# A change to a kernel

A Trainium2 kernel in Tile for eight cores. Each change is traced through the code before it is run; then its result is given, and at the end why.

## The inputs

From the reference program:

~~~python
kernel_name = 'mk_adj_resnorm_d4_adj_r2_aa1e63'
~~~

The reference program's inputs, by name, type and shape, before any split over the cores:

~~~text
x: bfloat16 [2048, 256]
adj: bfloat16 [2048, 2048]
L0_gnn_W: bfloat16 [8, 256, 32]
L0_gnn_b: bfloat16 [8, 32]
L1_gnn_W: bfloat16 [256, 1024]
L1_gnn_a: bfloat16 [4, 512, 1]
L2_gnn_W1: bfloat16 [512, 256]
L2_gnn_b1: bfloat16 [256]
L2_gnn_W2: bfloat16 [512, 256]
L2_gnn_b2: bfloat16 [256]
L3_gnn_W: bfloat16 [256, 256]
~~~

## The kernel

This version passes the check below.

~~~python
from contextlib import contextmanager
import concourse.bass as bass
from concourse import mybir
from concourse.libnrt import ArmIdentity
from concourse.masks import make_identity
from concourse.replica_groups import get_dma_mask_from_physical
BF = mybir.dt.bfloat16
F32 = mybir.dt.float32
ACTF = mybir.ActivationFunctionType
ALU = mybir.AluOpType
ENG = mybir.EngineType
CL = 20.0
LEAD = 2
DVE_TT = (15,)
WM = (15, 0, 4, 13)
def input_shard_spec():
    return {"adj": (("core_a", "core_b", "hbm"), None)}
def rank_address(arm, rank):
    logical = arm.logical - arm.logical % 8 + rank
    return next(ArmIdentity(k, n=128).pa for k in range(128) if ArmIdentity(k, n=128).logical == logical)
def kernel(tc, ins, outs):
    nc = tc.nc
    out = outs[0]
    groups = [list(range(8))]
    x, adj = ins["x"], ins["adj"]
    W0, b0 = ins["L0_gnn_W"], ins["L0_gnn_b"]
    W1, a1 = ins["L1_gnn_W"], ins["L1_gnn_a"]
    W2a, b2a, W2b, b2b = ins["L2_gnn_W1"], ins["L2_gnn_b1"], ins["L2_gnn_W2"], ins["L2_gnn_b2"]
    W3 = ins["L3_gnn_W"]
    with tc.sbuf_pool(name="sb", bufs=1) as sb, tc.sbuf_pool(name="wk", bufs=2) as wk, \
            tc.psum_pool(name="ps", bufs=1) as ps, \
            tc.manual_schedule(engines={ENG.PE, ENG.DVE, ENG.Activation, ENG.Pool}):
        def bank_a(shape, dt=F32):
            return ps.tile(shape, dt, name="pa", tag="a", bufs=4)
        def bank_t(shape, dt=BF):
            return ps.tile(shape, dt, name="pt", tag="t", bufs=2)
        def bank_y(shape=(128, 256)):
            return ps.tile(list(shape), F32, name="py", tag="y", bufs=2)
        a16 = sb.tile([16, 128], BF, name="a16")
        W1_sb = [sb.tile([128, 1024], BF, name=f"W1_sb{k}") for k in range(2)]
        adj_sb = [sb.tile([128, 2, 512], BF, name=f"adj_sb{g}") for g in range(4)]
        x_all = [sb.tile([128, 2, 2, 256], BF, name=f"x_all{g}") for g in range(4)]
        x_own = sb.tile([128, 2, 256], BF, name="x_own")
        W0_sb = [sb.tile([128, 8, 32], BF, name=f"W0_sb{k}") for k in range(2)]
        bias = sb.tile([128, 3, 256], BF, name="bias")
        nc.gpsimd.memset(bias[:], 0.0)
        W2a_sb = sb.tile([128, 4, 256], BF, name="W2a_sb")
        W2b_sb = sb.tile([128, 4, 256], BF, name="W2b_sb")
        W3_sb = sb.tile([128, 2, 256], BF, name="W3_sb")
        adjv = adj[:, :].rearrange("(p b) j -> p b j", b=2)
        xv = x[:, :].rearrange("(r p f) d -> p r f d", r=8, p=128)
        nc.sync.dma_start(out=a16[:], in_=a1[:, :, :].flatten().rearrange("(q d) -> q d", d=128))
        pid = nc.sync.partition_id()
        for g in range(4):
            nc.sync.dma_start(out=adj_sb[g][:], in_=adjv[:, :, g * 512:(g + 1) * 512])
        for g in range(4):
            if g == 2:
                for kc in range(2):
                    nc.sync.dma_start(out=W1_sb[kc][:], in_=W1[kc * 128:(kc + 1) * 128, :])
            if g == 3:
                for kc in range(2):
                    nc.sync.dma_start(out=W0_sb[kc][:], in_=W0[:, kc * 128:(kc + 1) * 128, :].rearrange("h k e -> k h e"))
            nc.sync.dma_start(out=x_all[g][:], in_=xv[:, 2 * g:2 * g + 2])
            if g == 0:
                for n, bsrc in enumerate((b0[:, :].flatten(), b2a[:], b2b[:])):
                    nc.sync.dma_start(out=bias[0:1, n], in_=bsrc.unsqueeze(0))
        nc.sync.dma_start(out=x_own[:], in_=x[bass.ds(pid * 256, 256), :].rearrange("(p f) d -> p f d", f=2))
        nc.scalar.preload_act_table_set("natural_log_exp_and_others")
        ident = sb.tile([128, 128], BF, name="ident")
        make_identity(nc, ident[:])
        junk = sb.tile([128, 512], BF, name="junk")
        nc.vector.memset(junk[:], 0.0)
        ones = sb.tile([128, 128], BF, name="ones")
        nc.vector.memset(ones[:], 1.0)
        eps = sb.tile([128, 1], F32, name="eps")
        nc.vector.memset(eps[:], 1e-5)
        nm256 = sb.tile([128, 128], BF, name="nm256")
        nc.vector.memset(nm256[:], -1.0 / 256)
        one1 = sb.tile([128, 1], F32, name="one1")
        nc.vector.memset(one1[:], 1.0)
        identp = sb.tile([128, 2, 256], BF, name="identp")
        nc.gpsimd.memset(identp[:], 0.0)
        for b in range(2):
            nc.gpsimd.tensor_copy(identp[:, b, b * 128:(b + 1) * 128], ident[:])
        X1 = [sb.tile([128, 142], F32, name=f"X1own{b}") for b in range(2)]
        X1b = [X1[b][:].bitcast(BF) for b in range(2)]
        x1 = [X1b[b][:, 0:256] for b in range(2)]
        E1f = [sb.tile([128, 8, 142], F32, name=f"E1_{b}") for b in range(2)]
        E1 = [E1f[b][:].bitcast(BF) for b in range(2)]
        XH = sb.tile([128, 3, 2, 131], F32, name="XH")
        XHb = XH[:].bitcast(BF)
        EH32 = [None] + [sb.tile([128, 8, 2, 131], F32, name=f"EH{h}") for h in range(1, 4)]
        EH = [None] + [EH32[h][:].bitcast(BF) for h in range(1, 4)]
        nc.gpsimd.memset(XHb[:, :, :, 256:258], 0.0)
        for b in range(2):
            nc.gpsimd.memset(X1[b][:], 0.0)
            nc.gpsimd.memset(X1b[b][:, 256:257], 4.0)
        e2_own = sb.tile([128, 2, 256], BF, name="e2_own")
        e3_own = sb.tile([128, 2, 256], BF, name="e3_own")
        e4_own = sb.tile([128, 2, 256], BF, name="e4_own")
        o_own = sb.tile([128, 2, 256], BF, name="o_own")
        E2 = [sb.tile([128, 8, 256], BF, name=f"E2_{b}") for b in range(2)]
        E3 = [sb.tile([128, 8, 256], BF, name=f"E3_{b}") for b in range(2)]
        E4 = [sb.tile([128, 8, 256], BF, name=f"E4_{b}") for b in range(2)]
        EO = [sb.tile([128, 8, 256], BF, name=f"EO_{b}") for b in range(2)]
        for b in range(2):
            nc.gpsimd.memset(EO[b][:], 0.0)
        adjT = sb.tile([128, 16, 2, 128], BF, name="adjT")
        eaT = [[sb.tile([128, 4, 256], BF, name=f"eaT{f}_{q}") for q in range(2)] for f in range(2)]
        def warm(n, width=256, early=False):
            pt = bank_y() if early else bank_t([128, 512], F32)
            for _ in range(n):
                nc.tensor.matmul(pt[:, 0:width], lhsT=junk[:, 0:128], rhs=junk[:, 0:width], start=True, stop=True)
        def agg_mm(accs, src, n, c, extra):
            for dc in range(2):
                nc.tensor.matmul(accs[dc][:], lhsT=src[:, dc * 128:(dc + 1) * 128],
                                 rhs=adjT[:, c].rearrange("p a i -> p (a i)"),
                                 start=(n == 0 and not extra), stop=(n == 15))
        def evac_agg(accs):
            res = wk.tile([128, 2, 256], BF, name="aggT0", bufs=1)
            nc.scalar.copy(res[:, 0], accs[0][:])
            nc.vector.tensor_copy(res[:, 1], accs[1][:])
            return res
        def agg_half(accs, E, f, b, first, rows=range(8)):
            for r in rows:
                for dc in range(2):
                    nc.tensor.matmul(accs[b][dc][:], lhsT=E[f][:, r, dc * 128:(dc + 1) * 128], rhs=adjT[:, 2 * r + f, b],
                                     start=(first and f == 0 and r == 0), stop=(f == 1 and r == 7))
        def stats(src):
            st = wk.tile([128, 6], F32, name="st", bufs=4)
            mv = wk.tile([128, 2], F32, name="mv", bufs=4)
            nc.vector.bn_stats(st[:], src)
            nc.vector.bn_aggr(mv[:], st[:])
            return mv
        def rsq(mv, scale=1.0, bias=None):
            rs = wk.tile([128, 1], F32, name="rs", bufs=4)
            nc.scalar.activation(rs[:], mv[:, 1:2], ACTF.Abs_reciprocal_sqrt, scale=scale, bias=eps[:] if bias is None else bias)
            return rs
        def ln_apply(dst, src, mv, rs):
            nc.vector.tensor_scalar(dst, src, mv[:, 0:1], rs[:], ALU.subtract, ALU.mult)
        def transpose_own(dst, src, b):
            pt = bank_t([128, 2, 128])
            for dc in range(2):
                nc.tensor.transpose(pt[:, dc], src[:, b, dc * 128:(dc + 1) * 128], ident[:])
            nc.vector.tensor_copy(dst[:, :, b * 128:(b + 1) * 128], pt[:])
        def adj_tr(g):
            pt = bank_t([128, 4, 2, 128])
            for c in range(4):
                r, f = (4 * g + c) // 2, c % 2
                for b in range(2):
                    nc.tensor.transpose(pt[:, c, b], adj_sb[g][:, b, (r % 2) * 256 + f:(r % 2) * 256 + 256:2], ident[:])
            nc.vector.tensor_copy(adjT[:, 4 * g:4 * g + 4], pt[:])
            for f in range(2):
                nc.scalar.activation(eaT[f][g // 2][:, 2 * (g % 2):2 * (g % 2) + 2],
                                     adjT[:, 4 * g + f:4 * g + 4:2].rearrange("p r a i -> p r (a i)"), ACTF.Exp)
        accs = [bank_a([128, 256]) for _ in range(2)]
        def agg0(g):
            for c in range(4 * g, 4 * g + 4):
                agg_mm(accs, x_all[g][:, (c // 2) % 2, c % 2], c, c, False)
        warm(12, early=True)
        for g in range(4):
            adj_tr(g)
            if g < 2:
                warm(2, early=True)
        aT = sb.tile([128, 16], BF, name="aT")
        bT = sb.tile([128, 2], F32, name="bT")
        pt = bank_t([128, 16])
        nc.tensor.transpose(pt[:], a16[:], ident[0:16, 0:16])
        nc.vector.tensor_copy(aT[:], pt[:])
        agg0(0)
        pt = bank_t([128, 2, 128])
        for dc in range(2):
            nc.tensor.transpose(pt[:, dc], bias[:, 0, dc * 128:(dc + 1) * 128], ident[:])
        nc.vector.tensor_copy(bT[:], pt[:, :, 0])
        agg0(1)
        W1T = sb.tile([128, 2, 8, 128], BF, name="W1T")
        for kc in range(2):
            pt = bank_t([128, 8, 128])
            for q in range(8):
                nc.tensor.transpose(pt[:, q], W1_sb[kc][:, q * 128:(q + 1) * 128], ident[:])
            (nc.vector.tensor_copy if kc else nc.scalar.copy)(W1T[:, kc], pt[:])
        pw = bank_a([128, 2, 4, 2])
        pm = bank_t([128, 8], F32)
        Wa = sb.tile([128, 2, 8], BF, name="Wa")
        Wac = sb.tile([128, 2, 8], BF, name="Wac")
        def wa_mm():
            for kc in range(2):
                for h in range(4):
                    for dc in range(2):
                        nc.tensor.matmul(pw[:, kc, h], lhsT=W1T[:, kc, 2 * h + dc],
                                         rhs=aT[:, 4 * h + dc:4 * h + 4:2], start=(dc == 0), stop=(dc == 1))
            nc.vector.tensor_copy(Wa[:].rearrange("p c (s h) -> p c s h", s=2), pw[:].rearrange("p c h s -> p c s h"))
        W0f = [W0_sb[kc][:].rearrange("p h e -> p (h e)") for kc in range(2)]
        W0T = sb.tile([128, 2, 2, 128], BF, name="W0T")
        Wz = sb.tile([128, 2, 8], BF, name="Wz")
        xbT = sb.tile([128, 2, 256], BF, name="xbT")
        agg0(2)
        wa_mm()
        pt = bank_t([128, 2, 2, 128])
        for kc in range(2):
            for dc in range(2):
                nc.tensor.transpose(pt[:, dc, kc], W0f[kc][:, dc * 128:(dc + 1) * 128], ident[:])
        nc.scalar.copy(W0T[:], pt[:])
        for kc in range(2):
            nc.tensor.matmul(pm[:], lhsT=nm256[:], rhs=Wa[:, kc], start=(kc == 0), stop=(kc == 1))
        for kc in range(2):
            nc.vector.tensor_tensor(Wac[:, kc], Wa[:, kc], pm[:], ALU.add)
        agg0(3)
        aggT = evac_agg(accs)
        pz = bank_a([128, 2, 8])
        for kc in range(2):
            for dc in range(2):
                nc.tensor.matmul(pz[:, kc], lhsT=W0T[:, dc, kc], rhs=Wac[:, dc], start=(dc == 0), stop=(dc == 1))
        ptx = bank_t([128, 2, 2, 128])
        for dc in range(2):
            for b in range(2):
                nc.tensor.transpose(ptx[:, dc, b], x_own[:, b, dc * 128:(dc + 1) * 128], ident[:])
        nc.vector.tensor_copy(Wz[:], pz[:])
        for dc in range(2):
            nc.scalar.activation(xbT[:, dc], ptx[:, dc].rearrange("p b i -> p (b i)"), ACTF.Identity, bias=bT[:, dc:dc + 1])
        ys = [bank_y() for _ in range(2)]
        for b in range(2):
            nc.tensor.matmul(ys[b][:], lhsT=ident[:], rhs=x_own[:, b], start=True, stop=False)
            nc.tensor.matmul(ys[b][:], lhsT=ones[:], rhs=bias[:, 0], start=False, stop=False)
            for kc in range(2):
                nc.tensor.matmul(ys[b][:], lhsT=aggT[:, kc, b * 128:(b + 1) * 128], rhs=W0f[kc], start=False, stop=(kc == 1))
        psd = bank_a([128, 2, 8])
        for b in range(2):
            rows = slice(b * 128, (b + 1) * 128)
            for kc in range(2):
                nc.tensor.matmul(psd[:, b], lhsT=aggT[:, kc, rows], rhs=Wz[:, kc], start=(kc == 0), stop=False)
            for dc in range(2):
                nc.tensor.matmul(psd[:, b], lhsT=xbT[:, dc, rows], rhs=Wac[:, dc], start=False, stop=(dc == 1))
        sdc = sb.tile([128, 2, 8], F32, name="sdc")
        sdr = [X1[b][:, 130:138] for b in range(2)]
        vp = [X1[b][:, 138:142] for b in range(2)]
        shl = sb.tile([128, 2, 2, 4], BF, name="shl")
        x1T = sb.tile([128, 2, 256], BF, name="x1T")
        r_bc = sb.tile([128, 4, 256], BF, name="r_bc")
        s_bc = sb.tile([128, 4, 256], F32, name="s_bc")
        dl = sb.tile([128, 2, 8], F32, name="dl")
        dl01 = sb.tile([128, 2, 8], F32, name="dl01")
        nmr = sb.tile([128, 1], F32, name="nmr")
        with tc.collective(replica_groups=groups, shared_outs=[t[:] for t in (*E1f, *EH32[1:])], sems=5) as cc:
            def send(k, dst, src):
                inc = cc.remote_dma_broadcast_einops(dst, src, remote_sem=cc.sems[k], repeat="R p f -> S p R f")
                cc.wait_inc(cc.sems[k], inc, acquire=[dst])
            stt = []
            for b in range(2):
                st = wk.tile([128, 6], F32, name="st", bufs=4)
                mv = wk.tile([128, 2], F32, name="mv", bufs=4)
                nc.vector.bn_stats(st[:], ys[b][:])
                nc.vector.bn_aggr(mv[:], st[:])
                stt.append([mv, wk.tile([128, 1], F32, name="lv", bufs=4), wk.tile([128, 1], F32, name="rs", bufs=4)])
            def rstd(b):
                mv, lv, rs = stt[b]
                nc.scalar.activation(lv[:], mv[:, 1:2], ACTF.Ln, bias=eps[:])
                nc.scalar.activation(rs[:], lv[:], ACTF.Exp, scale=-0.5)
            rstd(0)
            rstd(1)
            def x1_apply(b):
                mv, lv, rs = stt[b]
                if b == 0:
                    nc.vector.tensor_scalar(x1[0], ys[0][:], mv[:, 0:1], rs[:], ALU.subtract, ALU.mult)
                else:
                    nc.scalar.activation(x1[1], ys[1][:], ACTF.Identity, bias=nmr[:], scale=rs[:])
            for b in range(2):
                mv, lv, rs = stt[b]
                nc.vector.tensor_scalar(sdr[b], psd[:, b], rs[:], None, ALU.mult)
                if b == 1:
                    nc.vector.tensor_scalar(nmr[:], mv[:, 0:1], rs[:], -1.0, ALU.mult, ALU.mult)
                nc.vector.tensor_scalar(sdc[:, b], sdr[b], CL, -CL, ALU.min, ALU.max)
                nc.scalar.activation(X1[b][:, 129:130], sdc[:, b, 4:5], ACTF.Exp)
                nc.scalar.activation(vp[b], sdc[:, b, 4:8], ACTF.Exp, scale=0.01)
                x1_apply(b)
                send(b, E1f[b][:], X1[b][:])
            nc.vector.tensor_copy(shl[:, :, 0], sdc[:, :, 0:4])
            nc.vector.tensor_tensor(shl[:, :, 1], sdc[:, :, 0:4], shl[:, :, 0], ALU.subtract)
            warm(16)
            def s_rows(hp):
                pr = bank_y((128, 2, 256)) if hp else bank_a([128, 2, 256])
                for hh in range(2):
                    for b in range(2):
                        for lo in range(2):
                            nc.tensor.matmul(pr[:, hh, b * 128:(b + 1) * 128],
                                             lhsT=shl[:, b, lo, 2 * hp + hh:2 * hp + hh + 1].to_broadcast([128, 128]),
                                             rhs=ident[:], start=(lo == 0), stop=(lo == 1))
                nc.scalar.activation(r_bc[:, 2 * hp:2 * hp + 2], pr[:], ACTF.Exp, scale=0.99)
                return pr
            def head_rows(h):
                for b in range(2):
                    ph = bank_y() if h > 1 else bank_a([128, 256])
                    for dc in range(2):
                        nc.tensor.matmul(ph[:], lhsT=x1T[:, dc, b * 128:(b + 1) * 128],
                                         rhs=W1_sb[dc][:, h * 256:(h + 1) * 256], start=(dc == 0), stop=(dc == 1))
                    nc.scalar.activation(XHb[:, h - 1, b, 0:256], ph[:], ACTF.Copy, scale=vp[b][:, h:h + 1])
                send(1 + h, EH32[h][:].rearrange("p r f c -> p r (f c)"), XH[:, h - 1].rearrange("p f c -> p (f c)"))
            pr = s_rows(0)
            for b in range(2):
                pt = bank_t([128, 2, 128])
                for dc in range(2):
                    nc.tensor.transpose(pt[:, dc], x1[b][:, dc * 128:(dc + 1) * 128], ident[:])
                nc.vector.tensor_copy(x1T[:, :, b * 128:(b + 1) * 128], pt[:])
            for b in range(2):
                nc.vector.tensor_copy(XH[:, :, b, 130:131], sdc[:, b, 5:8].unsqueeze(2))
                nc.vector.tensor_scalar(XHb[:, :, b, 256:257], vp[b][:, 1:4].unsqueeze(2), 4.0, None, ALU.mult)
                nc.scalar.activation(XH[:, :, b, 129:130], sdc[:, b, 5:8].unsqueeze(2), ACTF.Exp, scale=0.99)
            head_rows(1)
            y1 = []
            y1p = sb.tile([128, 2, 256], F32, name="y1p")
            def y1_init():
                for b in range(2):
                    y1.append(bank_y())
                    nc.tensor.matmul(y1[b][:], lhsT=ident[:], rhs=x1[b], start=True, stop=False)
            Ps, pos, atts = {}, {}, {}
            def produce(t):
                h, g = t // 4, t % 4
                f, r0 = g // 2, (4 * g) % 8
                if t in (0, 2):
                    nc.vector.tensor_scalar(dl[:, f], E1f[f][:, :, 134], CL, -CL, ALU.min, ALU.max)
                    nc.vector.tensor_scalar(dl01[:, f], dl[:, f], 0.01, None, ALU.mult)
                P = Ps[t] = wk.tile([128, 4, 256], BF, name="P", bufs=8)
                for k in (1, 2, 3, 0):
                    r = r0 + k
                    if k == 1:
                        tmp = wk.tile([128, 256], F32, name="tmp", bufs=4)
                        if h == 0:
                            nc.scalar.activation(tmp[:], pr[:, 0] if t < 2 else s_bc[:, h], ACTF.Relu, bias=dl[:, f, r:r + 1])
                            nc.scalar.activation(P[:, k], tmp[:], ACTF.Exp, scale=0.99, bias=dl01[:, f, r:r + 1])
                        else:
                            nc.scalar.activation(tmp[:], s_bc[:, h], ACTF.Relu, bias=EH32[h][:, r, f, 130:131])
                            nc.scalar.activation(P[:, k], tmp[:], ACTF.Exp, scale=0.99)
                    elif h == 0:
                        (nc.gpsimd if (t, k) == (0, 0) else nc.vector).tensor_scalar(P[:, k], r_bc[:, h], E1f[f][:, r, 129:130], E1f[f][:, r, 138:139], ALU.mult, ALU.max)
                    else:
                        nc.vector.tensor_scalar(P[:, k], r_bc[:, h], EH32[h][:, r, f, 129:130], 1.0, ALU.mult, ALU.max)
                    if k == 3:
                        nc.vector.tensor_tensor(P[:, 2:4], P[:, 2:4], eaT[f][r0 // 4][:, 2:4], ALU.mult)
                eng = nc.vector if t in DVE_TT else nc.gpsimd
                eng.tensor_tensor(P[:, 0:2], P[:, 0:2], eaT[f][r0 // 4][:, 0:2], ALU.mult)
            def mm_units(units):
                for b in range(2):
                    for t, k in units:
                        att_mm(t, k, b)
            def att_mm(t, k, b):
                h, g = t // 4, t % 4
                f, r0 = g // 2, (4 * g) % 8
                if h not in pos:
                    pos[h] = [bank_a([128, 257]) for _ in range(2)]
                nc.tensor.matmul(pos[h][b][:], lhsT=Ps[t][:, k, b * 128:(b + 1) * 128],
                                 rhs=E1[f][:, r0 + k, 0:257] if h == 0 else EH[h][:, r0 + k, f, 0:257],
                                 start=(g == 0 and k == 2), stop=(g == 3 and k == 1))
            def recip(h, b):
                rz = wk.tile([128, 1], F32, name="rz", bufs=4)
                nc.vector.reciprocal(rz[:], pos[h][b][:, 256:257])
                return rz
            def epilogue(h):
                att = atts[h] = wk.tile([128, 2, 256], BF, name="att")
                for b in range(2):
                    rz = recip(h, b)
                    nc.scalar.activation(att[:, b], pos[h][b][:, 0:256], ACTF.Copy, scale=rz[:])
            def tail_tr():
                att = atts[0]
                attT = atts["T"] = wk.tile([128, 2, 2, 128], BF, name="attT", bufs=1)
                pt = bank_t([128, 2, 2, 128])
                for b in range(2):
                    for dc in range(2):
                        nc.tensor.transpose(pt[:, b, dc], att[:, b, dc * 128:(dc + 1) * 128], ident[:])
                nc.scalar.copy(attT[:], pt[:])
            def tail_mm(h):
                for b in range(2):
                    if h == 0:
                        for dc in range(2):
                            nc.tensor.matmul(y1[b][:], lhsT=atts["T"][:, b, dc], rhs=W1_sb[dc][:, 0:256], start=False, stop=False)
                    else:
                        nc.tensor.matmul(y1[b][:], lhsT=ident[:], rhs=atts[h][:, b], start=False, stop=(h == 2))
            for t in range(16 + LEAD):
                if t == 2:
                    nc.scalar.copy(s_bc[:, 0:2], pr[:])
                    head_rows(2)
                if t == 4:
                    pr1 = s_rows(1)
                    nc.scalar.copy(s_bc[:, 2:4], pr1[:])
                if t == 6:
                    head_rows(3)
                if t < 16:
                    produce(t)
                if t == 5:
                    for wt, src in ((W2a_sb, W2a), (W2b_sb, W2b), (W3_sb, W3)):
                        nc.gpsimd.memset(wt[:, 0, 0:2], 0.0)
                        nc.sync.dma_start(out=wt[:], in_=src[:, :].rearrange("(c k) n -> k c n", k=128))
                if t == 15:
                    nc.scalar.preload_act_table_set("abs_reciprocal_sqrt_and_small")
                c = t - LEAD
                if c >= 0:
                    if c == 15:
                        tail_mm(2)
                        mm_units([(15, 2), (15, 3), (14, 0), (14, 1), (15, 0), (15, 1)])
                    else:
                        mm_units([(c, 2), (c, 3)])
                        if c > 0:
                            mm_units([(c - 1, 0), (c - 1, 1)])
                    if c in (4, 8, 13):
                        epilogue(c // 4 - 1)
                    if c == 7:
                        tail_tr()
                    if c == 9:
                        y1_init()
                        tail_mm(0)
                    if c == 11:
                        tail_mm(1)
        y1f = sb.tile([128, 2, 256], F32, name="y1f")
        mvs, rss = [None] * 2, [None] * 2
        for b in range(2):
            nc.scalar.copy(y1p[:, b], y1[b][:])
        def last_head(b):
            rz = recip(3, b)
            nc.vector.scalar_tensor_tensor(y1f[:, b], pos[3][b][:, 0:256], rz[:], y1p[:, b], ALU.mult, ALU.add)
        def nbias(mv, rs):
            nb = wk.tile([128, 1], F32, name="nb", bufs=4)
            nc.vector.tensor_scalar(nb[:], mv[:, 0:1], rs[:], -1.0, ALU.mult, ALU.mult)
            return nb
        def own_T(dst, src, b):
            pt = bank_t([128, 2, 128])
            for dc in range(2):
                nc.tensor.transpose(pt[:, dc], src[:, b, dc * 128:(dc + 1) * 128], ident[:])
            nc.scalar.copy(dst[:, :, b * 128:(b + 1) * 128], pt[:])
        @contextmanager
        def exchange(Es, own):
            with tc.collective(replica_groups=groups, shared_outs=[o[:] for o in Es], sems=len(Es)) as cc:
                def send(b):
                    inc = cc.remote_dma_broadcast_einops(Es[b][:], own[:, b], remote_sem=cc.sems[b], repeat="R p f -> S p R f")
                    cc.wait_inc(cc.sems[b], inc, acquire=[Es[b][:]])
                yield send
        x2T = sb.tile([128, 2, 256], BF, name="x2T")
        hT = sb.tile([128, 2, 256], BF, name="hT")
        xh = sb.tile([128, 2, 256], F32, name="xh")
        y3 = sb.tile([128, 2, 256], F32, name="y3")
        x3s = sb.tile([128, 2, 256], F32, name="x3s")
        y4 = sb.tile([128, 2, 256], F32, name="y4")
        with exchange(E2, e2_own) as send:
            warm(WM[0])
            dg = bank_t([128, 2], F32)
            for b in range(2):
                for c in range(16):
                    nc.tensor.matmul(dg[:, b:b + 1], lhsT=adjT[:, c, b], rhs=ones[:, 0:1], start=(c == 0), stop=(c == 15))
            last_head(0)
            mvs[0] = stats(y1f[:, 0])
            rss[0] = rsq(mvs[0])
            ln_apply(e2_own[:, 0], y1f[:, 0], mvs[0], rss[0])
            send(0)
            last_head(1)
            mvs[1] = stats(y1f[:, 1])
            rss[1] = rsq(mvs[1])
            ln_apply(e2_own[:, 1], y1f[:, 1], mvs[1], rss[1])
            send(1)
        deg1 = sb.tile([128, 2], F32, name="deg1")
        epsd = sb.tile([128, 2], F32, name="epsd")
        sqd = sb.tile([128, 2], F32, name="sqd")
        nc.vector.tensor_scalar(deg1[:], dg[:], 1.0, None, ALU.add)
        nc.vector.tensor_scalar(epsd[:], deg1[:], 1e-5, None, ALU.mult)
        nc.scalar.activation(sqd[:], deg1[:], ACTF.Abs_reciprocal_sqrt)
        nc.vector.tensor_tensor(sqd[:], sqd[:], deg1[:], ALU.mult)
        def conv(E, own, ownT, W, nb, warms, after, act_evac=False, after2=None):
            accs = [[bank_a([128, 128]) for _ in range(2)] for _ in range(2)]
            ys = [bank_y() for _ in range(2)]
            own_T(ownT, own, 0)
            warm(warms)
            def fin(b):
                res = wk.tile([128, 2, 128], BF, name="aggT")
                nc.scalar.copy(res[:, 0], accs[b][0][:])
                (nc.scalar.copy if act_evac and b else nc.vector.tensor_copy)(res[:, 1], accs[b][1][:])
                for dc in range(2):
                    nc.tensor.matmul(ys[b][:], lhsT=res[:, dc], rhs=W[:, 2 + dc], start=False, stop=(dc == 1))
            agg_half(accs, E, 0, 0, True)
            own_T(ownT, own, 1)
            for b in range(2):
                nc.tensor.matmul(ys[b][:], lhsT=ones[:], rhs=bias[:, nb], start=True, stop=False)
                for dc in range(2):
                    nc.tensor.matmul(ys[b][:], lhsT=ownT[:, dc, b * 128:(b + 1) * 128], rhs=W[:, dc], start=False, stop=False)
            agg_half(accs, E, 0, 1, True)
            agg_half(accs, E, 1, 0, True)
            agg_half(accs, E, 1, 1, True, range(4))
            fin(0)
            after(0, ys[0])
            agg_half(accs, E, 1, 1, True, range(4, 8))
            fin(1)
            if after2:
                after2(0)
            after(1, ys[1])
            if after2:
                after2(1)
        with exchange(E3, e3_own) as send:
            def after(b, y):
                if b == 0:
                    nc.scalar.activation(e3_own[:, b], y[:], ACTF.Relu)
                else:
                    nc.vector.tensor_scalar(e3_own[:, b], y[:], 0.0, None, ALU.max)
                send(b)
            conv(E2, e2_own, x2T, W2a_sb, 1, WM[1], after)
        for b in range(2):
            nc.vector.tensor_tensor(xh[:, b], e3_own[:, b], e2_own[:, b], ALU.add)
        with exchange(E4, e4_own) as send:
            def after(b, y):
                nc.vector.scalar_tensor_tensor(y3[:, b], y[:], 0.0, xh[:, b], ALU.max, ALU.add)
                mvs[b] = stats(y3[:, b])
            def after2(b):
                ln_apply(e4_own[:, b], y3[:, b], mvs[b], rsq(mvs[b], scale=deg1[:, b:b + 1], bias=epsd[:, b:b + 1]))
                send(b)
            conv(E3, e3_own, hT, W2b_sb, 2, WM[2], after, True, after2)
        for b in range(2):
            rx = wk.tile([128, 1], F32, name="rx")
            nc.vector.tensor_tensor(rx[:], rsq(mvs[b])[:], sqd[:, b:b + 1], ALU.mult)
            ln_apply(x3s[:, b], y3[:, b], mvs[b], rx)
        accs = [[bank_a([128, 128]) for _ in range(2)] for _ in range(2)]
        def own4(b):
            for dc in range(2):
                nc.tensor.matmul(accs[b][dc][:], lhsT=e4_own[:, b, dc * 128:(dc + 1) * 128], rhs=ident[:], start=True, stop=False)
        warm(WM[3])
        own4(0)
        ov = out[:, :].rearrange("(r p f) d -> p r f d", r=8, p=128)
        pieces = [(0, 0, 64), (0, 64, 128), (1, 0, 64), (1, 64, 128)]
        with tc.collective(replica_groups=groups, shared_outs=[o[:] for o in EO], sems=4) as cc:
            def to_root(b):
                for arm in tc.SwitchCoreId([ENG.Pool, ENG.SP], n=128):
                    r, root = arm.logical % 8, rank_address(arm, 0)
                    if r == 0 and b == 0:
                        cc.wait_entry_barrier(synchronizes=[EO[b][:]])
                    for k, (bb, lo, hi) in enumerate(pieces):
                        if bb != b:
                            continue
                        if r:
                            cc.remote_dma(EO[b][lo:hi, r], o_own[lo:hi, b], remote_sem=cc.sems[k], pid=root.pnc, routing_id=root.rid,
                                          dma_engine_mask=get_dma_mask_from_physical(arm.pa.phys, root.phys))
                        else:
                            inc = sum(get_dma_mask_from_physical(rank_address(arm, q).phys, root.phys).bit_count() for q in range(1, 8))
                            cc.wait_inc(cc.sems[k], inc, acquire=[EO[b][lo:hi]])
                            if lo == 0:
                                nc.sync.dma_start(out=ov[:, 0, b], in_=o_own[:, b])
                            nc.sync.dma_start(out=ov[lo:hi, 1:8, b], in_=EO[b][lo:hi, 1:8])
            def fin4(b):
                res = wk.tile([128, 2, 128], BF, name="aggT")
                nc.scalar.copy(res[:, 0], accs[b][0][:])
                (nc.scalar.copy if b else nc.vector.tensor_copy)(res[:, 1], accs[b][1][:])
                y = bank_y()
                for dc in range(2):
                    nc.tensor.matmul(y[:], lhsT=res[:, dc], rhs=W3_sb[:, dc], start=(dc == 0), stop=(dc == 1))
                return y
            def stat4(b, y):
                nc.vector.scalar_tensor_tensor(y4[:, b], y[:], 0.0, x3s[:, b], ALU.max, ALU.add)
                mvs[b] = stats(y4[:, b])
            def out4(b):
                ln_apply(o_own[:, b], y4[:, b], mvs[b], rsq(mvs[b], bias=epsd[:, b:b + 1]))
                to_root(b)
            agg_half(accs, E4, 0, 0, False)
            own4(1)
            agg_half(accs, E4, 0, 1, False)
            agg_half(accs, E4, 1, 0, False)
            agg_half(accs, E4, 1, 1, False, range(4))
            stat4(0, fin4(0))
            agg_half(accs, E4, 1, 1, False, range(4, 8))
            y = fin4(1)
            out4(0)
            stat4(1, y)
            out4(1)
~~~

## The check

Each version is built for the chip and then run in the instruction-level simulator with its race detector on. The run must end, and the outputs must be finite and agree with the reference within bounds. A version can fail by a data race, a semaphore race, a deadlock, NaN or inf, wrong values, a read of memory that it has not written, or a refusal by the build. The simulator fills memory that was never written with NaN and refuses most reads of bytes that still belong to an earlier tile. Tile gives a tile its slot at its first write; tiles of one tag take their slots in the order in which the code first writes them, while other ready work may be reordered; a deadlock over slots is found when the kernel is built.

## Change 1, to the kernel above

~~~diff
--- before.py
+++ after.py
@@ -6,6 +6,7 @@
 from concourse.replica_groups import get_dma_mask_from_physical
 BF = mybir.dt.bfloat16
 F32 = mybir.dt.float32
+I32 = mybir.dt.int32
 ACTF = mybir.ActivationFunctionType
 ALU = mybir.AluOpType
 ENG = mybir.EngineType
@@ -78,6 +79,8 @@
         nc.vector.memset(nm256[:], -1.0 / 256)
         one1 = sb.tile([128, 1], F32, name="one1")
         nc.vector.memset(one1[:], 1.0)
+        identf = sb.tile([128, 128], F32, name="identf")
+        nc.gpsimd.tensor_copy(identf[:], ident[:])
         identp = sb.tile([128, 2, 256], BF, name="identp")
         nc.gpsimd.memset(identp[:], 0.0)
         for b in range(2):
@@ -274,9 +277,13 @@
                 nc.scalar.activation(vp[b], sdc[:, b, 4:8], ACTF.Exp, scale=0.01)
                 x1_apply(b)
                 send(b, E1f[b][:], X1[b][:])
+            pe = bank_t([128, 256], F32)
             nc.vector.tensor_copy(shl[:, :, 0], sdc[:, :, 0:4])
             nc.vector.tensor_tensor(shl[:, :, 1], sdc[:, :, 0:4], shl[:, :, 0], ALU.subtract)
-            warm(16)
+            for n in range(16):
+                nc.tensor.matmul(pe[:], lhsT=ones[:], rhs=eaT[n % 2][n // 8][:, (n // 2) % 4], start=(n == 0), stop=(n == 15))
+            lnE = sb.tile([128, 256], F32, name="lnE")
+            nc.scalar.activation(lnE[:], pe[:], ACTF.Ln)
             def s_rows(hp):
                 pr = bank_y((128, 2, 256)) if hp else bank_a([128, 2, 256])
                 for hh in range(2):
@@ -313,6 +320,9 @@
                     y1.append(bank_y())
                     nc.tensor.matmul(y1[b][:], lhsT=ident[:], rhs=x1[b], start=True, stop=False)
             Ps, pos, atts = {}, {}, {}
+            big = sb.tile([128, 3], F32, name="big")
+            small = sb.tile([128, 3], BF, name="small")
+            flag = sb.tile([128, 1], I32, name="flag")
             def produce(t):
                 h, g = t // 4, t % 4
                 f, r0 = g // 2, (4 * g) % 8
@@ -389,6 +399,15 @@
                     for wt, src in ((W2a_sb, W2a), (W2b_sb, W2b), (W3_sb, W3)):
                         nc.gpsimd.memset(wt[:, 0, 0:2], 0.0)
                         nc.sync.dma_start(out=wt[:], in_=src[:, :].rearrange("(c k) n -> k c n", k=128))
+                if t == 16:
+                    for f in range(2):
+                        nc.vector.tensor_reduce(big[:, f:f + 1], E1f[f][:, :, 130:138], mybir.AxisListType.XY, ALU.max, apply_absolute_value=True)
+                    nc.vector.tensor_reduce(big[:, 2:3], lnE[:], mybir.AxisListType.X, ALU.max, apply_absolute_value=True)
+                    nc.vector.tensor_scalar(small[:], big[:], CL, None, ALU.is_le)
+                    pc = bank_t([128, 1], F32)
+                    for k in range(3):
+                        nc.tensor.matmul(pc[:], lhsT=ones[:], rhs=small[:, k:k + 1], start=(k == 0), stop=(k == 2))
+                    nc.vector.tensor_scalar(flag[:], pc[:], 384.0, None, ALU.is_lt)
                 if t == 15:
                     nc.scalar.preload_act_table_set("abs_reciprocal_sqrt_and_small")
                 c = t - LEAD
@@ -409,7 +428,52 @@
                         tail_mm(0)
                     if c == 11:
                         tail_mm(1)
+        unsafe = nc.values_load(flag[0:1, 0:1], engines=[ENG.PE, ENG.DVE, ENG.Activation], min_val=0, max_val=1)
+        fT = sb.tile([128, 16, 128], F32, name="fT")
+        fC = sb.tile([128, 16, 128], F32, name="fC")
+        fP = sb.tile([128, 16, 128], BF, name="fP")
+        fPT = sb.tile([128, 16, 128], BF, name="fPT")
+        fA = sb.tile([128, 256], BF, name="fA")
+        fAT = sb.tile([128, 2, 128], BF, name="fAT")
+        fm = sb.tile([128, 2], F32, name="fm")
+        def true_max(b):
+            nc.vector.tensor_copy(y1f[:, b], x1[b])
+            for h in range(4):
+                for n in range(16):
+                    r, f = n // 2, n % 2
+                    pd = bank_y((128, 128))
+                    nc.tensor.matmul(pd[:], lhsT=E1f[f][:, r, 134 + h:135 + h].to_broadcast([128, 128]), rhs=identf[:], start=True, stop=True)
+                    nc.vector.tensor_scalar(fT[:, n], pd[:], sdr[b][:, h:h + 1], None, ALU.add)
+                    nc.vector.tensor_scalar(fC[:, n], pd[:], CL, -CL, ALU.min, ALU.max)
+                    nc.vector.scalar_tensor_tensor(fT[:, n], fT[:, n], 0.01, fT[:, n], ALU.mult, ALU.max)
+                    nc.vector.tensor_tensor(fT[:, n], fT[:, n], adj_sb[r // 2][:, b, (r % 2) * 256 + f:(r % 2) * 256 + 256:2], ALU.add)
+                nc.vector.tensor_reduce(fm[:, 0:1], fT[:].rearrange("p n j -> p (n j)"), mybir.AxisListType.X, ALU.max)
+                nc.vector.tensor_scalar(fT[:], fT[:], fm[:, 0:1], None, ALU.subtract)
+                if h:
+                    nc.vector.scalar_tensor_tensor(fT[:], fC[:], -0.01, fT[:], ALU.mult, ALU.add)
+                nc.scalar.activation(fP[:], fT[:], ACTF.Exp)
+                acc = bank_a([128, 257])
+                for n in range(16):
+                    pt = bank_t([128, 128])
+                    nc.tensor.transpose(pt[:], fP[:, n], ident[:])
+                    nc.vector.tensor_copy(fPT[:, n], pt[:])
+                    nc.tensor.matmul(acc[:], lhsT=fPT[:, n], rhs=EH[h][:, n // 2, n % 2, 0:257] if h else E1[n % 2][:, n // 2, 0:257],
+                                     start=(n == 0), stop=(n == 15))
+                nc.vector.reciprocal(fm[:, 1:2], acc[:, 256:257])
+                if h:
+                    nc.vector.scalar_tensor_tensor(y1f[:, b], acc[:, 0:256], fm[:, 1:2], y1f[:, b], ALU.mult, ALU.add)
+                else:
+                    nc.vector.tensor_scalar(fA[:], acc[:, 0:256], fm[:, 1:2], None, ALU.mult)
+                    pt = bank_t([128, 2, 128])
+                    for dc in range(2):
+                        nc.tensor.transpose(pt[:, dc], fA[:, dc * 128:(dc + 1) * 128], ident[:])
+                    nc.vector.tensor_copy(fAT[:], pt[:])
+                    acc = bank_a([128, 256])
+                    for dc in range(2):
+                        nc.tensor.matmul(acc[:], lhsT=fAT[:, dc], rhs=W1_sb[dc][:, 0:256], start=(dc == 0), stop=(dc == 1))
+                    nc.vector.tensor_tensor(y1f[:, b], acc[:], y1f[:, b], ALU.add)
         y1f = sb.tile([128, 2, 256], F32, name="y1f")
+        deg1 = sb.tile([128, 2], F32, name="deg1")
         mvs, rss = [None] * 2, [None] * 2
         for b in range(2):
             nc.scalar.copy(y1p[:, b], y1[b][:])
@@ -444,20 +508,23 @@
             for b in range(2):
                 for c in range(16):
                     nc.tensor.matmul(dg[:, b:b + 1], lhsT=adjT[:, c, b], rhs=ones[:, 0:1], start=(c == 0), stop=(c == 15))
+            nc.vector.tensor_scalar(deg1[:], dg[:], 1.0, None, ALU.add)
             last_head(0)
+            with tc.If(unsafe != 0):
+                true_max(0)
             mvs[0] = stats(y1f[:, 0])
             rss[0] = rsq(mvs[0])
             ln_apply(e2_own[:, 0], y1f[:, 0], mvs[0], rss[0])
             send(0)
             last_head(1)
+            with tc.If(unsafe != 0):
+                true_max(1)
             mvs[1] = stats(y1f[:, 1])
             rss[1] = rsq(mvs[1])
             ln_apply(e2_own[:, 1], y1f[:, 1], mvs[1], rss[1])
             send(1)
-        deg1 = sb.tile([128, 2], F32, name="deg1")
         epsd = sb.tile([128, 2], F32, name="epsd")
         sqd = sb.tile([128, 2], F32, name="sqd")
-        nc.vector.tensor_scalar(deg1[:], dg[:], 1.0, None, ALU.add)
         nc.vector.tensor_scalar(epsd[:], deg1[:], 1e-5, None, ALU.mult)
         nc.scalar.activation(sqd[:], deg1[:], ACTF.Abs_reciprocal_sqrt)
         nc.vector.tensor_tensor(sqd[:], sqd[:], deg1[:], ALU.mult)
~~~

### Trace

1. The hunks, in order.
 - `I32` is named.
 - `identf` [128,128] F32 is copied from `ident` on Pool.
 - `pe`, a tag "t" tile, takes the place of `warm(16)`. It gets 16 matmuls over `eaT`, and `Ln` writes `lnE`.
 - `big`, `small` and `flag` are declared.
 - At t == 16 three reductions, a compare, `pc` (tag "t") and a second compare into `flag` are added.
 - `values_load` puts `flag` in registers of PE, DVE and Activation. Seven scratch tiles and `true_max` follow (tags y, t, a).
 - `deg1` is written earlier.
 - Two `tc.If` blocks call `true_max`.

2. `identf`: `nc.gpsimd.tensor_copy(identf[:], ident[:])` reads the tile that `make_identity` filled on the preceding line group. Both sides are SBUF, so Pool is legal. A dependency on `ident` is tracked by Tile. Closed.

3. `pe`: does the loop cover all sixteen column chunks once?
 - n=0 gives `eaT[0][0][:,0]`, n=7 gives `eaT[1][0][:,3]`, n=8 gives `eaT[0][1][:,0]`, n=15 gives `eaT[1][1][:,3]`.
 - Each slice is [128,256], all written by `adj_tr`.
 - `start` is set only at n=0 and `stop` at 15, in a tile of 1024 bytes, one bank.
 - The result on every partition is the sum of 2048 exponentials, and its logarithm is finite and normally near 8.

4. Slots of tag "t" (two). `pe` is first written by PE after the `psd` work and released by `nc.scalar.activation(lnE[:], pe[:], ACTF.Ln)`. The next users are the two transposes of `x1`, copied out by DVE. Can Activation wait on PE work behind those transposes? Before `Ln`, Activation has only `rstd`, the exponentials and `x1_apply`, which need `ys` and `psd`, both written earlier on PE. No cycle.

5. Table set for `Ln`: `natural_log_exp_and_others` is preloaded, and the Trainium skill's ScalarE page lists both exp and ln in it. The removed `warm(16)` wrote only scratch that nothing reads, so no wait of meaning goes with it.

6. The check at t == 16.
 - `E1f[f][:, :, 130:138]` is [128,8,8]. Columns 130 to 137 are `sdr`, sent with `X1`, and both halves were acquired through `cc.wait_inc`; `produce` already read them.
 - `lnE` was written in step 3.
 - `big` columns 0, 1 and 2 are all written before `small` reads the tile.
 - `small` holds 0 or 1 in BF16, exact; it is a compare output, not an accumulated sum.
 - `pc` sums 128 partitions three times, so a safe run gives 384, and `is_lt` 384 gives 0. The fp32 result 0 or 1 converts exactly to int32.

7. Does this stall the engines? DVE has finished `produce(15)`. PE issues the three `pc` matmuls before the units of c=14 and waits for `small`, which needs nothing later from PE. `flag` needs `pc`. The previous "t" tile, from `tail_tr` at c=7, was already copied by Activation. No cycle.

8. `flag[0:1, 0:1]` is loaded on PE, DVE and Activation. Inside `true_max` the calls are `nc.tensor`, `nc.vector` and `nc.scalar` only, so every engine of the branch has the value. Pool and SP have no instruction there.

9. PSUM in the first branch.
 - Tag y: `y1[0]` and `y1[1]` were copied to `y1p` before; both slots are free for the 64 `pd` tiles.
 - Tag t: `dg` would hold one slot; it is now read by `nc.vector.tensor_scalar(deg1[:], dg[:], ...)` before the branch, and the warm tile has no later user. Both slots can be had.
 - Tag a: `pos[3][1]` stays live until `last_head(1)`, after the branch. The other three slots are reusable, and `true_max` needs at most two at a time (`acc` for head 0 and the second `acc`). If slots come from the free pool, five accumulators in sequence do not need `pos[3][1]`'s bank.

10. Order on DVE with the moved `deg1`: it waits for the 32 `dg` matmuls, which PE issues after the attention units and which depend on `adjT` and `ones` only. Later readers `epsd`, `sqd` and `after2` come after the write. Closed.

11. Operands of `true_max`.
 - `pd`: lhsT is a broadcast F32 column, rhs `identf` F32, so each row is column 134+h over the 128 nodes of (r, f), the destination score.
 - `fT[:, n]` is written by the add before the in-place leaky step. `fC[:, n]` is written for n=0..15 before the h>0 read.
 - `adj_sb[r // 2][:, b, ...:2]` selects the same columns as `adj_tr`; n=15 gives r=7, f=1, slice 257:512:2, 128 wide.
 - No DVE instruction has two PSUM tensor inputs; `acc` appears with SBUF `y1f`. All starts are partition 0, so the VectorE quadrant hazard does not apply.

12. Values in the branch. Head 0 multiplies by `E1[...][0:257]`, whose column 256 is 4.0, so the reciprocal includes the mean over four heads. Heads 1 to 3 use `EH`, already scaled by exp(0.01·clamped d), and `fC` times -0.01 cancels that. `y1f` starts from `x1[b]`, matching the identity matmul of `y1_init`. Finite: the row maximum is subtracted before the exponential.

13. Activation table: `Exp` in the branch differs from the preloaded reciprocal-root set. The Trainium skill's ScalarE page says a compiler pass puts a load before each activation needing one. A wrong set would follow only if that pass failed. Held as slight doubt.

14. SBUF, within a few KiB of the limit by estimate.
 - Inputs and weights 29440; constants with `identf` 3336; `X1`, `E1`, `XH`, `EH` 38520; own tiles 4096; eight exchange tiles 32768; `adjT` and `eaT` 16384; small weights, `W1T`, `W0T`, `xbT` about 6300; `x1T`, `r_bc`, `s_bc` and small about 7500.
 - `lnE` and `y1p` 3072; scratch 8192+8192+4096+4096+512+512 = 25600; `y1f` and later tiles 12288; wk about 25600 plus 900.
 - Sum about 205,800 bytes, against about 208 KiB. It fits by about 7 KiB.

15. Both branches overwrite `y1f[:, b]` after `last_head(b)` and before `stats`; the scratch is shared, but branch 1 follows branch 0 on the same engines, with Tile's tracked dependencies. `send` reads `e2_own` after `ln_apply`, so the remote copy follows.

16. Weighing: no certain fault was met. The riskiest new access is the branch's use of tag "t" beside `dg`, closed by the moved `deg1` line. Remaining doubt lies with the conditional inside a collective, and with SBUF margin. The forecast is a pass.

Verdict before the run: it passes the check (chance of passing: 70 in 100).

### Result

The version deadlocked.

~~~text
concourse.bass_interp.DeadlockException: Deadlock detected!
Tile pa_1055 (needed by I-954, BassTileConditionalBlock from kernel.py::513) is waiting for a slot of tag 'a' of pool 'ps' (bufs=4); only 1 of that tag's slots is held (by pa_805), but this control-flow block can't start until as many are free as its body uses.
If the tiles on a line above must be live at the same time, raise bufs= for their tag or give some of them another tag.
Core 0, ins I-1633, InstBNStats from kernel.py::135 deadlocked waiting for instruction I-1630, InstTensorScalarPtr from kernel.py::464 to complete in instruction I-1633
Core 0, ins I-1633, InstBNStats from kernel.py::135 deadlocked waiting for instruction I-954, BassTileConditionalBlock from kernel.py::513 to start in instruction I-1633
Core 0, ins I-1634, InstBNStatsAggregate from kernel.py::136 deadlocked waiting for instruction I-1633, InstBNStats from kernel.py::135 to complete in instruction I-1634
Core 0, ins I-1636, InstActivation from kernel.py::140 deadlocked waiting for instruction I-1634, InstBNStatsAggregate from kernel.py::136 to complete in instruction I-1636
Core 0, ins I-1636, InstActivation from kernel.py::140 deadlocked waiting for instruction I-954, BassTileConditionalBlock from kernel.py::513 to start in instruction I-1636
Core 0, ins I-1637, InstTensorScalarPtr from kernel.py::143 deadlocked waiting for instruction I-1634, InstBNStatsAggregate from kernel.py::136 to complete in instruction I-1637
Core 0, ins I-1637, InstTensorScalarPtr from kernel.py::143 deadlocked waiting for instruction I-1636, InstActivation from kernel.py::140 to complete in instruction I-1637
Core 0, ins I-1637, InstTensorScalarPtr from kernel.py::143 deadlocked waiting for instruction I-1630, InstTensorScalarPtr from kernel.py::464 to complete in instruction I-1637
[cut]
~~~

## Trying a fix

The message stops at `pa_1055`: the conditional block of line 513, the first `tc.If(unsafe != 0)`, cannot start until as many tag "a" slots are free as its body uses. `pa_805` holds one of four. `true_max` makes five tag "a" tiles: `acc` in each of four heads and a second `acc` in head 0. Counted as the message says, by what the body uses, they need all four slots. The held tile is most likely `pos[3][1]`, whose last reader, `last_head(1)`, stands after the block, so neither can proceed. The `BNStats` and later waits only follow; the message is cut. Step 9 counted tiles live at once and let slots be reused around the held one. The two `bank_a` calls in `true_max` set it off. A repair must make the body need at most three slots. One `acc` per call does so in both blocks and leaves the usual path's order alone.

~~~diff
--- before.py
+++ after.py
@@ -439,4 +439,5 @@
         def true_max(b):
             nc.vector.tensor_copy(y1f[:, b], x1[b])
+            acc = bank_a([128, 257])
             for h in range(4):
                 for n in range(16):
@@ -453,5 +454,4 @@
                     nc.vector.scalar_tensor_tensor(fT[:], fC[:], -0.01, fT[:], ALU.mult, ALU.add)
                 nc.scalar.activation(fP[:], fT[:], ACTF.Exp)
-                acc = bank_a([128, 257])
                 for n in range(16):
                     pt = bank_t([128, 128])
@@ -469,8 +469,7 @@
                         nc.tensor.transpose(pt[:, dc], fA[:, dc * 128:(dc + 1) * 128], ident[:])
                     nc.vector.tensor_copy(fAT[:], pt[:])
-                    acc = bank_a([128, 256])
                     for dc in range(2):
-                        nc.tensor.matmul(acc[:], lhsT=fAT[:, dc], rhs=W1_sb[dc][:, 0:256], start=(dc == 0), stop=(dc == 1))
-                    nc.vector.tensor_tensor(y1f[:, b], acc[:], y1f[:, b], ALU.add)
+                        nc.tensor.matmul(acc[:, 0:256], lhsT=fAT[:, dc], rhs=W1_sb[dc][:, 0:256], start=(dc == 0), stop=(dc == 1))
+                    nc.vector.tensor_tensor(y1f[:, b], acc[:, 0:256], y1f[:, b], ALU.add)
         y1f = sb.tile([128, 2, 256], F32, name="y1f")
         deg1 = sb.tile([128, 2], F32, name="deg1")
~~~

The body now uses one tag "a" slot while three are free. Reuse of `acc` is ordered: each product starts afresh, and Tile makes it wait for the DVE reads of the one before. Tags "y" and "t" need two slots each, and `y1`, `dg` and the warm tile are released before the block. The deadlock may have hidden a fault in the conditional or its activation table. A pass is more likely than not. Chance of passing: 77 in 100.

The patched version passed the check.

The run confirms that one `acc` per call ends the deadlock; the patched version was not run on a chip. The patch cures the fault, which only the first block had: at the second, `last_head(1)` has already read `pos[3][1]`, so no tag "a" slot was held against it. The printed result does not show whether the run took either branch, so the pass does not by itself vouch for the values that `true_max` computes. It gives up rotating accumulators between heads in the branch. "A repair must make the body need at most three slots" is too strong: moving `last_head(1)` before the first `tc.If` would free the held slot instead, though no run tested that.

## Why change 1 failed

The deciding rule is in the message: a control-flow block takes its demand for slots at entry, "as many are free as its body uses", whatever the peak that is live at once. The held tile is `pos[3][1]`, the one tag "a" tile written before the block and still read after it, and `tc.manual_schedule` fixes the Vector order around it. Before the change it was harmless, because no block stood between the two `last_head` calls.

On a chip. The build stops while the instructions are being ordered, so no program exists and nothing reaches a chip.

The trace in hindsight. Step 9 had the right place, tag and live tile, and then closed on "If slots come from the free pool, five accumulators in sequence do not need `pos[3][1]`'s bank." That treated the conditional as straight-line code in which each tile takes a slot at its own first write. The notion that a block takes its whole demand at entry was never tested.

Its "at most two at a time" is true as a bound, though loose. The first `acc` is read into `fA` before the second is written, so data flow needs one, and the patched version passes with one.

Step 16 named tag "t" beside `dg` as the riskiest access, which was the wrong tag, although the moved `deg1` line does close that one.

To carry over. When a conditional block that allocates pool tiles is put between a tile's write and its last read, count all the slots of each tag that its body uses against those free at the block's entry, not the peak that is live at once.
